# Widening the scale of the split fp16 attention operands, with matching changes to the size factors, row maxima, band offset and exponential

A Trainium2 kernel in raw Bass, reviewed for correctness before it was run.

## The reference

~~~python
import numpy as np
import jax
import jax.numpy as jnp
def _softmax(x, axis=-1):
    return jax.nn.softmax(x, axis=axis)
def _gelu(x):
    return jax.nn.gelu(x, approximate=True)
def _silu(x):
    return jax.nn.silu(x)
def _sigmoid(x):
    return jax.nn.sigmoid(x)
def _layernorm(x, axis=-1, eps=1e-05):
    m = jnp.mean(x, axis=axis, keepdims=True)
    v = jnp.var(x, axis=axis, keepdims=True)
    return (x - m) / jnp.sqrt(v + eps)
def _scatter_add(tgt, idx, src, axis=0):
    return tgt.at[idx].add(src)
def _segment_sum(src, seg, n):
    return jax.ops.segment_sum(src, seg, n)
kernel_name = 'mk_prb_d1_jaxref_r4_a04eaa'
def setup_inputs(seed: int=0):
    np.random.seed(seed)
    _w = jnp.asarray
    def _L0_attn_setup():
        import jax, jax.numpy as jnp
        import numpy as np
        B, L, E, H, WINDOW = (4, 256, 256, 16, 4)
        D = E // H
        SCALING = D ** (-0.5)
        def _get_relative_embeddings(emb, length):
            pad_length = max(length - (WINDOW + 1), 0)
            if pad_length > 0:
                emb = jnp.pad(emb, ((0, 0), (pad_length, pad_length), (0, 0)))
            start = max(WINDOW + 1 - length, 0)
            return emb[:, start:start + 2 * length - 1]
        def _rel_to_abs(x):
            bh, length, _ = x.shape
            x = jnp.pad(x, ((0, 0), (0, 0), (0, 1)))
            xf = x.reshape(bh, length * 2 * length)
            xf = jnp.pad(xf, ((0, 0), (0, length - 1)))
            xfin = xf.reshape(bh, length + 1, 2 * length - 1)
            return xfin[:, :length, length - 1:]
        def _abs_to_rel(x):
            bh, length, _ = x.shape
            x = jnp.pad(x, ((0, 0), (0, 0), (0, length - 1)))
            xf = x.reshape(bh, length * (2 * length - 1))
            xf = jnp.pad(xf, ((0, 0), (length, 0)))
            xfin = xf.reshape(bh, length, 2 * length)
            return xfin[:, :, 1:]
        key = jax.random.key(seed)
        ks = jax.random.split(key, 12)
        s = E ** (-0.5)
        return {'hidden_states': jax.random.normal(ks[0], (B, L, E), dtype=jnp.float32), 'Wq': jax.random.normal(ks[1], (E, E), dtype=jnp.float32) * s, 'bq': jnp.zeros((E,), dtype=jnp.float32), 'Wk': jax.random.normal(ks[2], (E, E), dtype=jnp.float32) * s, 'bk': jnp.zeros((E,), dtype=jnp.float32), 'Wv': jax.random.normal(ks[3], (E, E), dtype=jnp.float32) * s, 'bv': jnp.zeros((E,), dtype=jnp.float32), 'Wo': jax.random.normal(ks[4], (E, E), dtype=jnp.float32) * s, 'bo': jnp.zeros((E,), dtype=jnp.float32), 'emb_rel_k': jax.random.normal(ks[5], (1, 2 * WINDOW + 1, D), dtype=jnp.float32) * SCALING, 'emb_rel_v': jax.random.normal(ks[6], (1, 2 * WINDOW + 1, D), dtype=jnp.float32) * SCALING}
    _L0_attn_in = _L0_attn_setup()
    def _L0_ffn_setup():
        import jax, jax.numpy as jnp
        import numpy as np
        HIDDEN = 256
        FFN = 1024
        NUM_EXPERTS = 8
        TOP_K = 2
        BATCH, SEQ = (2, 512)
        key = jax.random.key(seed)
        ks = jax.random.split(key, 6)
        s_h = 1.0 / np.sqrt(HIDDEN)
        s_f = 1.0 / np.sqrt(FFN)
        return {'hidden_states': jax.random.normal(ks[0], (BATCH, SEQ, HIDDEN), jnp.float32), 'gate_w': jax.random.uniform(ks[1], (HIDDEN, NUM_EXPERTS), jnp.float32, -s_h, s_h), 'gate_b': jax.random.uniform(ks[2], (NUM_EXPERTS,), jnp.float32, -s_h, s_h), 'w1': jax.random.uniform(ks[3], (NUM_EXPERTS, HIDDEN, FFN), jnp.float32, -s_h, s_h), 'w3': jax.random.uniform(ks[4], (NUM_EXPERTS, HIDDEN, FFN), jnp.float32, -s_h, s_h), 'w2': jax.random.uniform(ks[5], (NUM_EXPERTS, FFN, HIDDEN), jnp.float32, -s_f, s_f)}
    _L0_ffn_in = _L0_ffn_setup()
    _d = {'L0_attn_hidden_states': _L0_attn_in['hidden_states'], 'L0_attn_Wq': _L0_attn_in['Wq'], 'L0_attn_bq': _L0_attn_in['bq'], 'L0_attn_Wk': _L0_attn_in['Wk'], 'L0_attn_bk': _L0_attn_in['bk'], 'L0_attn_Wv': _L0_attn_in['Wv'], 'L0_attn_bv': _L0_attn_in['bv'], 'L0_attn_Wo': _L0_attn_in['Wo'], 'L0_attn_bo': _L0_attn_in['bo'], 'L0_attn_emb_rel_k': _L0_attn_in['emb_rel_k'], 'L0_attn_emb_rel_v': _L0_attn_in['emb_rel_v'], 'L0_ffn_gate_w': _L0_ffn_in['gate_w'], 'L0_ffn_gate_b': _L0_ffn_in['gate_b'], 'L0_ffn_w1': _L0_ffn_in['w1'], 'L0_ffn_w3': _L0_ffn_in['w3'], 'L0_ffn_w2': _L0_ffn_in['w2']}
    _x0 = _d['L0_attn_hidden_states']
    _d['L0_attn_hidden_states'] = jax.random.normal(jax.random.fold_in(jax.random.key(seed), 1), (4, 1024, 256), dtype=_x0.dtype)
    del _x0
    return _d
def reference(L0_attn_hidden_states, L0_attn_Wq, L0_attn_bq, L0_attn_Wk, L0_attn_bk, L0_attn_Wv, L0_attn_bv, L0_attn_Wo, L0_attn_bo, L0_attn_emb_rel_k, L0_attn_emb_rel_v, L0_ffn_gate_w, L0_ffn_gate_b, L0_ffn_w1, L0_ffn_w3, L0_ffn_w2):
    def _L0_attn_ref(hidden_states, Wq, bq, Wk, bk, Wv, bv, Wo, bo, emb_rel_k, emb_rel_v):
        import jax, jax.numpy as jnp
        import numpy as np
        B, L, E, H, WINDOW = (4, 256, 256, 16, 4)
        D = E // H
        SCALING = D ** (-0.5)
        def _get_relative_embeddings(emb, length):
            pad_length = max(length - (WINDOW + 1), 0)
            if pad_length > 0:
                emb = jnp.pad(emb, ((0, 0), (pad_length, pad_length), (0, 0)))
            start = max(WINDOW + 1 - length, 0)
            return emb[:, start:start + 2 * length - 1]
        def _rel_to_abs(x):
            bh, length, _ = x.shape
            x = jnp.pad(x, ((0, 0), (0, 0), (0, 1)))
            xf = x.reshape(bh, length * 2 * length)
            xf = jnp.pad(xf, ((0, 0), (0, length - 1)))
            xfin = xf.reshape(bh, length + 1, 2 * length - 1)
            return xfin[:, :length, length - 1:]
        def _abs_to_rel(x):
            bh, length, _ = x.shape
            x = jnp.pad(x, ((0, 0), (0, 0), (0, length - 1)))
            xf = x.reshape(bh, length * (2 * length - 1))
            xf = jnp.pad(xf, ((0, 0), (length, 0)))
            xfin = xf.reshape(bh, length, 2 * length)
            return xfin[:, :, 1:]
        bsz, tgt_len, _ = hidden_states.shape
        def shape(t):
            return t.reshape(bsz, tgt_len, H, D).transpose(0, 2, 1, 3).reshape(bsz * H, tgt_len, D)
        q = shape((hidden_states @ Wq + bq) * SCALING)
        k = shape(hidden_states @ Wk + bk)
        v = shape(hidden_states @ Wv + bv)
        src_len = k.shape[1]
        attn_weights = jnp.einsum('btd,bsd->bts', q, k)
        rel_k = _get_relative_embeddings(emb_rel_k, src_len)
        rel_logits = jnp.einsum('btd,md->btm', q, rel_k[0])
        attn_weights = attn_weights + _rel_to_abs(rel_logits)
        attn_probs = jax.nn.softmax(attn_weights, axis=-1)
        attn_output = jnp.einsum('bts,bsd->btd', attn_probs, v)
        rel_v = _get_relative_embeddings(emb_rel_v, src_len)
        rel_weights = _abs_to_rel(attn_probs)
        attn_output = attn_output + jnp.einsum('btm,md->btd', rel_weights, rel_v[0])
        out = attn_output.reshape(bsz, H, tgt_len, D).transpose(0, 2, 1, 3).reshape(bsz, tgt_len, E)
        return out @ Wo + bo
    def _L0_ffn_ref(hidden_states, gate_w, gate_b, w1, w3, w2):
        import jax, jax.numpy as jnp
        import numpy as np
        HIDDEN = 256
        FFN = 1024
        NUM_EXPERTS = 8
        TOP_K = 2
        BATCH, SEQ = (2, 512)
        B, S, D = hidden_states.shape
        T = B * S
        x = hidden_states.reshape(T, D)
        logits = x @ gate_w + gate_b
        probs = jax.nn.softmax(logits.astype(jnp.float32), axis=-1)
        top_w, top_idx = jax.lax.top_k(probs, TOP_K)
        top_w = top_w / jnp.sum(top_w, axis=-1, keepdims=True)
        combine = jnp.zeros((T, NUM_EXPERTS), jnp.float32)
        combine = combine.at[jnp.arange(T)[:, None], top_idx].set(top_w)
        combine = combine.astype(x.dtype)
        h = jax.nn.silu(jnp.einsum('td,edf->tef', x, w1)) * jnp.einsum('td,edf->tef', x, w3)
        out_e = jnp.einsum('tef,efd->ted', h, w2)
        out = jnp.einsum('ted,te->td', out_e, combine)
        return out.reshape(B, S, D)
    x = L0_attn_hidden_states
    xn = _layernorm(x, axis=-1)
    x = x + _L0_attn_ref(xn, L0_attn_Wq, L0_attn_bq, L0_attn_Wk, L0_attn_bk, L0_attn_Wv, L0_attn_bv, L0_attn_Wo, L0_attn_bo, L0_attn_emb_rel_k, L0_attn_emb_rel_v) + _L0_ffn_ref(xn, L0_ffn_gate_w, L0_ffn_gate_b, L0_ffn_w1, L0_ffn_w3, L0_ffn_w2)
    return x
_drawn_inputs = setup_inputs
def setup_inputs(seed=0):
    import zlib
    import numpy as np
    out = dict(_drawn_inputs(seed))
    spreads = {'L0_attn_bq': (0.0, 0.8),
     'L0_attn_bk': (0.0, 0.8),
     'L0_attn_bv': (0.0, 0.1),
     'L0_attn_bo': (0.0, 0.1)}
    factors = {'L0_attn_emb_rel_k': 8.0, 'L0_attn_emb_rel_v': 8.0, 'L0_ffn_gate_b': 3.805}
    for name, (base, spread) in spreads.items():
        noise = np.random.default_rng([zlib.crc32(name.encode()), seed]).standard_normal(out[name].shape)
        drawn = base * np.exp(spread * noise) if base else spread * noise
        out[name] = jnp.asarray(drawn.astype(out[name].dtype))
    for name, factor in factors.items():
        out[name] = (out[name] * factor).astype(out[name].dtype)
    return out
~~~

## The kernel before

This version passed the check below.

Parts that the change does not touch are left out, as marked.

~~~python
import concourse.bass as bass
from concourse import mybir
from contextlib import ExitStack
F32 = mybir.dt.float32
BF16 = mybir.dt.bfloat16
F16 = mybir.dt.float16
ALU = mybir.AluOpType
ACT = mybir.ActivationFunctionType
AX = mybir.AxisListType
P = 128
NB, L, E = 4, 1024, 256
H, D = 16, 16
T = NB * L
NT = T // P
TB = L // P
KC = E // P
CH = 512
NC = T // CH
CT = CH // P
W = 4
NM = 2 * W + 1
HG = 4
NG = NB * H // HG
VW = 32
PARTS = 2
Q_PARTS = (0, 0, 1)
K_PARTS = (1, 0, 0)
ROWS = len(Q_PARTS) * D
MROWS = 2
SIDE = P // 2
STACK = SIDE + MROWS
ONE = 2.0 ** 15
REACH = 2.0 ** 27
BW = P + 2 * W
X = 8
F = 1024
FC = F // P
TS = 2 * P
XE = E + 4
NS = 2 * T // TS + X - 1
N_ZERO = NS * TS // P // 6
FAR = -1e30
LOW = -3e38
HIDE = L + (TB - 1) * P
EPS = 1e-5
def after(eng, sem, value):
    if not (isinstance(value, int) and value <= 0):
        eng.wait_ge(sem, value)
def scratch(nc):
    def dram(name, shape, dt):
        return nc.dram_tensor(name, shape, dt, kind="Internal").ap()
    return dict(
        xn=dram("xn_rows", [T, E], F32),
        q=dram("q_rows", [T, E], F32),
        k=dram("k_rows", [W + T + W, E], F32),
        v=dram("v_rows", [W + T + W, E], F32),
        vx=dram("vx_rows", [T, H * VW], F32),
        sq=dram("q_parts", [PARTS, NB, H // HG, HG, D, L], F16),
        sk=dram("k_parts", [PARTS, NB, H // HG, HG, D, L], F16),
        xs=dram("slot_rows", [NS * TS, XE], F32),
        moe=dram("expert_sums", [T + P, E], F32),
    )
def norm_and_project(nc, c, dr, x, Wq, bq, Wk, bk, Wv, bv, rel_k, gate_w, gate_b, band, dst, meta, spare, table, iota_e, slot_expert, size, w1, w3, wsum):
    with ExitStack() as ctx:
        def sb(name, shape, dt=F32):
            return ctx.enter_context(nc.sbuf_tensor("a_" + name, shape, dt))
        def ps(name, shape, dt=F32):
            return ctx.enter_context(nc.psum_tensor("a_" + name, shape, dt))
        def sem(name):
            return ctx.enter_context(nc.semaphore("a_" + name))
        w = {n: sb("w" + n, [P, KC, E]) for n in "qkv"}
        bcol = sb("bcol", [P, 2, KC])
        gw = sb("gw", [P, KC, X])
        gb = sb("gb", [P, X])
        bvb = sb("bvb", [P, E])
        relk = sb("relk", [P, NM])
        hmask = sb("hmask", [P, 8])
# ... lines 78 to 117 left out
        N_LOAD = 3 + 2 + 2 + 1 + 8 + 2
        RELW = NM * H
        RG = RELW + X
# ... lines 121 to 128 left out
        with nc.Block() as block:
# ... lines 130 to 200 left out
            def _(dve):
                def normed(n):
                    STEPS = 4
                    def link(ins, k):
                        ins.then_inc(dchain, 1)
                        dve.wait_ge(dchain, n * STEPS + k)
                    dve.wait_ge(x_in, 16 * (n + 1))
                    for i in range(CT - 1):
                        nc.vector.bn_stats(st[:, i, :], xt[:, i, :])
                    link(nc.vector.bn_stats(st[:, CT - 1, :], xt[:, CT - 1, :]), 1)
                    nc.vector.tensor_tensor(mv[:, 0, :], st[:, :, 1], st[:, :, 4], ALU.add)
                    nc.vector.tensor_tensor(mv[:, 1, :], st[:, :, 1], st[:, :, 4], ALU.subtract)
                    link(nc.vector.tensor_tensor(mv[:, 2, :], st[:, :, 2], st[:, :, 5], ALU.add), 2)
                    nc.vector.tensor_scalar(mv[:, 0, :], mv[:, 0, :], 0.5, None, ALU.mult)
                    nc.vector.tensor_scalar(mv[:, 2, :], mv[:, 2, :], 1.0 / E, EPS, ALU.mult, ALU.add)
                    link(nc.vector.scalar_tensor_tensor(out=mv[:, 1, :], in0=mv[:, 1, :], scalar=0.25, in1=mv[:, 1, :],
                                                        op0=ALU.mult, op1=ALU.mult), 3)
                    nc.vector.tensor_tensor(std[:], mv[:, 1, :], mv[:, 2, :], ALU.add).then_inc(var_ok, 1)
                    dve.wait_ge(std_ok, n + 1)
                    link(nc.vector.reciprocal(rstd[:], std[:]), 4)
                    after(dve, tp_ok, n)
                    after(dve, st_xn, 16 * n)
# ... lines 223 to 238 left out
                def relative(n):
                    dve.wait_ge(rel_ok, n + 1)
                    for i in range(CT):
                        o = (i % 2) * RG
                        nc.vector.tensor_tensor(logits[:, n * CT + i, :], pv[:, i // 2, o + RELW:o + RG], gb[:], ALU.add)
                        src = pv[:, i // 2, o:o + RELW].rearrange("p (c m h) -> p c m h", c=2, m=NM)
                        for k in range(KC):
                            last = nc.vector.tensor_tensor(
                                band[:, n * CT + i, :, k * 8:(k + 1) * 8], src[:, k, :, :],
                                c["edge"][:, n * CT + i, :].rearrange("p (m o) -> p m o", o=1).broadcast_to([P, NM, 8]),
                                ALU.add)
                    last.then_inc(rel_out, 1)
                def chunk(n, u, b):
                    if not isinstance(n, int) or n + 1 < NC:
                        normed(n + 1)
                    values(n)
                    dve.wait_ge(part_ok[0], n + 1)
                    after(dve, st_part[1], 16 * 2 * KC * n)
                    for a in range(2):
                        rows = slice(a * KC, (a + 1) * KC)
                        last = nc.vector.scalar_tensor_tensor(out=part[1][:, rows, :], in0=qkT[:, rows, :], scalar=size[:, a:a + 1],
                                                              in1=part[0][:, rows, :], op0=ALU.mult, op1=ALU.subtract)
                    last.then_inc(part_ok[1], 1)
                    relative(n)
                def sizes():
                    steps = [0]
                    def then(ins):
                        steps[0] += 1
                        ins.then_inc(size_ok, 1)
                        dve.wait_ge(size_ok, steps[0])
                    dve.wait_ge(square_ok, 2)
                    dve.wait_ge(norm_ok, 1)
                    then(nc.vector.scalar_tensor_tensor(out=bound[:], in0=pv[:, 0, :].rearrange("p (a e) -> p a e", a=2),
                                                        scalar=float(E), in1=bound[:], op0=ALU.mult, op1=ALU.add))
                    nc.vector.tensor_reduce(most[:, 2:3], pv[:, 1, 0:NM], AX.X, ALU.max)
                    then(nc.vector.tensor_reduce(most[:, 0:2], bound[:], AX.X, ALU.max))
                    nc.vector.tensor_scalar(most[:, 0:1], most[:, 0:1], 2.0 / D, 1e-6, ALU.mult, ALU.max)
                    then(nc.vector.scalar_tensor_tensor(out=most[:, 3:4], in0=most[:, 1:2], scalar=2.0, in1=most[:, 2:3],
                                                        op0=ALU.mult, op1=ALU.add))
                    nc.vector.tensor_scalar(most[:, 1:2], most[:, 3:4], 2.0, 1e-6, ALU.mult, ALU.max).then_inc(most_ok, 1)
                    dve.wait_ge(root_ok, 1)
                    then(nc.vector.reciprocal(most[:, 2:4], most[:, 0:2]))
                    nc.vector.tensor_tensor(size[:, 0:1], most[:, 1:2], most[:, 2:3], ALU.mult)
                    nc.vector.tensor_tensor(size[:, 1:2], most[:, 0:1], most[:, 3:4], ALU.mult)
                    then(nc.vector.tensor_tensor(size[:, 2:3], most[:, 2:3], most[:, 3:4], ALU.mult))
                    then(nc.vector.tensor_scalar(size[:, 2:3], size[:, 2:3], REACH, 1.0, ALU.mult, ALU.min))
                    nc.vector.tensor_scalar(size[:, 2:3], size[:, 2:3], float(D) ** -0.5, None, ALU.mult).then_inc(most_ok, 1)
                normed(0)
                sizes()
                dve.wait_ge(w_in, 16 * N_LOAD)
                dve.wait_ge(const_ok, 3)
                chunks(dve, chunk)
            @block.scalar
            def _(act):
                def root(n):
                    act.wait_ge(var_ok, n + 1)
                    nc.scalar.activation(std[:], std[:], ACT.Sqrt).then_inc(std_ok, 1)
                def keep_normed(n, u):
                    act.wait_ge(tp_ok, n + 1)
                    for k in range(KC):
                        last = nc.scalar.copy(xnT[:, u, k, :], pT[:, k, :])
                    last.then_inc(xnT_ok, 1)
                def chunk(n, u, b):
                    more = not isinstance(n, int) or n + 1 < NC
                    load_weights(n)
                    if more:
                        root(n + 1)
                    act.wait_ge(qk_ok, n + 1)
                    after(act, part_ok[1], n)
                    for a in range(2 * KC):
                        last = nc.scalar.activation(qkT[:, a, :], pqk[:, a, :], ACT.Identity,
                                                    bias=bcol[:, a // KC, a % KC:a % KC + 1],
                                                    scale=size[:, 2:3] if a < KC else 1.0)
                    last.then_inc(qkT_ok, 1)
                    act.wait_ge(qkT_ok, n + 1)
                    after(act, st_part[0], 16 * 2 * KC * n)
                    for a in range(2):
                        rows = slice(a * KC, (a + 1) * KC)
                        last = nc.scalar.activation(part[0][:, rows, :], qkT[:, rows, :], ACT.Copy, scale=size[:, a:a + 1])
                    last.then_inc(part_ok[0], 1)
                    if more:
                        keep_normed(n + 1, 1 - u)
                    act.wait_ge(rows_ok, n + 1)
                    after(act, st_rows, 32 * n)
                    for i in range(2):
                        last = nc.scalar.copy(qrow[:, 2 * i:2 * i + 2, :],
                                              pqk[:, i, :].rearrange("p (i e) -> p i e", i=2))
                    last.then_inc(qrow_ok, 1)
                    for i in range(2):
# ... lines 328 to 349 left out
                act.wait_ge(most_ok, 2)
                nc.scalar.activation(size[:, 0:2], size[:, 0:2], ACT.Sqrt)
                nc.scalar.activation(bcol[:, 0, :], bcol[:, 0, :], ACT.Copy, scale=size[:, 2:3]).then_inc(bias_ok, 1)
                act.wait_ge(bias_ok, 1)
                chunks(act, chunk)
# ... lines 355 to 412 left out
def attention(nc, c, dr, band, bmax, neg, oa, dst, meta, spare):
    XS = 2 * TB * HG
    PIECES, FOLDS = 3, 4
    MLEAD = 9
    QUOTA = 52
    X1 = TB * HG
    B1, B2, BP = 2, 3, 4
    with ExitStack() as ctx:
        def sb(name, shape, dt=F32):
            return ctx.enter_context(nc.sbuf_tensor("t_" + name, shape, dt))
        def ps(name, shape, dt=F32):
            return ctx.enter_context(nc.psum_tensor("t_" + name, shape, dt))
        def sem(name):
            return ctx.enter_context(nc.semaphore("t_" + name))
# ... lines 427 to 431 left out
        vx = sb("vx", [P, 2, TB, HG * VW])
        pr = sb("pr", [P, BP, HG, CH])
        mx = sb("mx", [P, HG, TB])
        seen = sb("seen", [P, 2, L], BF16)
        mb = sb("mb", [P, HG, TB])
        mparts = sb("mparts", [P, 4, HG, TB], F16)
        mt = sb("mt", [2 * HG * TB, P], F16)
# ... lines 439 to 449 left out
        s1 = ps("s1", [P, B1, L])
        s2 = ps("s2", [P, B2, CH])
        po = ps("po", [P, CH])
        in1, in2, vin, ones_ok = sems("in1_"), sems("in2_"), sems("vin"), sem("ones_ok")
        zeros_ok = sem("zeros_ok")
        s1_ok, mx_ok, chain, mparts_ok, mt_ps_ok, mt_ok, m_in = (
            sem("s1_ok"), sem("mx_ok"), sem("chain"), sem("mparts_ok"), sem("mt_ps_ok"), sem("mt_ok"), sem("m_in"))
        s2_ok, exp_ok, pv_ok, ot_ok, otT_ok, oa_ok = (
            sem("s2_ok"), sem("exp_ok"), sem("pv_ok"), sem("ot_ok"), sem("otT_ok"), sem("oa_ok"))
        sq = dr["sq"].rearrange("s b g h d c -> (b g) s d h c")
        sk = dr["sk"].rearrange("s b g h d c -> (b g) s d h c")
        N_STACK = 2 * ROWS // D
        vd = dr["vx"].rearrange("(b i p) (g v) -> b g p i v", p=P, i=TB, v=HG * VW)
        def turn(u, n):
            return (u * XS + n) % B2
        def freed(g, u, n):
            return g * XS + n - 2 + (1 if u == 0 and n < 2 else 0)
        def value_turn(k):
            half, i = k // TB, k % TB
            return half * TB * HG + max((12, 13, 14)[i] if i < 3 else 0, HG * (i + 1) + 2)
        def far_pieces(tile, half):
            pieces = []
            for r in range(2):
                first = tile * P + r * SIDE - W
                a, b = max(first, half * CH), min(first + SIDE + 2 * W, half * CH + CH)
                if a < b:
                    pieces.append((r, a - half * CH, b - a, a - (tile * P - W)))
# ... lines 477 to 482 left out
        with nc.Block() as block:
# ... lines 484 to 539 left out
            def _(pool):
                for u in range(2):
                    nc.gpsimd.memset(ks[SIDE:STACK, u], ONE).then_inc(ones_ok, 1)
                pool.wait_ge(ones_ok, 2)
                nc.gpsimd.memset(zero[:], 0.0).then_inc(zero_ok, 1)
# ... lines 545 to 575 left out
                def send(t):
# ... lines 577 to 584 left out
                    for k in range(2):
                        nc.gpsimd.indirect_dma_start(
                            out=dr["xs"], out_offset=bass.IndirectOffsetOnAxis(ap=dst[:, t, k:k + 1], axis=0),
                            in_=xn[:, m % 2, t % CT, :], in_offset=None).then_inc(sent[m % 2], 16)
                load_rows(0)
                load_rows(1)
# ... lines 591 to 596 left out
                for t in range(TB, NT):
                    pool.wait_ge(mparts_ok, (t - TB) // 2 + 1)
                    products(t, t % 2, t // 2)
                    fold(t, t % 2)
# ... lines 601 to 608 left out
            def _(pe):
# ... lines 610 to 620 left out
                def pass2(g, u, n):
                    half, i, h, bank = n // (TB * HG), n // HG % TB, n % HG, turn(u, n)
                    after(pe, exp_ok, freed(g, u, n))
                    far = far_pieces(i, half)
                    last = nc.tensor.matmul(s2[:, bank, :], ks[highs, u, h, i * P:(i + 1) * P],
                                            qs[highs, u, h, half * CH:(half + 1) * CH],
                                            start=True, stop=not far, tile_position=(SIDE, 0))
                    for x, (r, a, m, j) in enumerate(far):
                        last = nc.tensor.matmul(s2[:, bank, a:a + m], c["eye"][SIDE:P, r, :], c["far"][SIDE:P, r, j:j + m],
                                                start=False, stop=(x == len(far) - 1), tile_position=(SIDE, 0))
                    last.then_inc(s2_ok, 1)
                def values(g, u, k):
                    half, i = k // TB, k % TB
                    pe.wait_ge(exp_ok, g * XS + HG * (k + 1))
                    if i == 0:
                        after(pe, oa_ok, 2 * g + half)
                    for h in range(HG):
                        last = nc.tensor.matmul(po[h * VW:(h + 1) * VW, :], vx[:, u, i, h * VW:(h + 1) * VW],
                                                pr[:, k % BP, h, :], start=(i == 0), stop=(i == TB - 1),
                                                tile_position=(0, h * VW))
                    last.then_inc(pv_ok, 1)
# ... lines 642 to 646 left out
                def maximum_rows(g):
                    pe.wait_ge(mparts_ok, g + 1)
                    nc.tensor.transpose(s1[:, 0, 0:P // 2].bitcast(F16), mparts[:].rearrange("p j h i -> p (j h i)"),
                                        c["ident16"][:]).then_inc(mt_ps_ok, 1)
# ... lines 651 to 682 left out
                group(NG - 1, 1, NG // 2, more=False)
                values(NG - 1, 1, 2 * TB - 1)
                output_rows(NG - 1, 1)
            @block.vector
            def _(dve):
                CHAIN = 3
                bmax_v = bmax[:].rearrange("p (b i) (g h) -> p b g h i", i=TB, h=HG)
                neg_v = neg[:].rearrange("p (b i) (g h) -> p b g h i", i=TB, h=HG)
                def channel_sums(t, u, piece):
                    M = NM // PIECES
                    if piece == 0:
                        dve.wait_ge(mul_ok, t + 1)
                        after(dve, band_ok, t - 1)
                    nc.vector.tensor_reduce(
                        dot[:, u, piece * M * H:(piece + 1) * M * H],
                        kw[:, u, piece * M * E:(piece + 1) * M * E].rearrange("p (q d) -> p q d", d=D),
                        AX.X, ALU.add).then_inc(part_ok, 1)
                def band_maximum(t):
                    dve.wait_ge(band_ok, t + 1)
                    nc.vector.tensor_reduce(bmax[:, t, :], band[:, t, :, :].rearrange("p m h -> p h m"),
                                            AX.X, ALU.max).then_inc(bmax_ok, 1)
                def maxima(b, v):
                    def link(ins, k):
                        ins.then_inc(chain, 1)
                        dve.wait_ge(chain, g * CHAIN + k)
                    g, u = NG // NB * b + v, v % 2
                    g0 = g == 0
                    for n in range(X1):
                        h, i, buf = n // TB, n % TB, n % B1
                        if g0 and n % HG > 0:
                            channel_sums(n // HG, n // HG % 2, n % HG - 1)
                        elif g0 and n // HG > 1:
                            band_maximum(n // HG - 2)
                        elif not g0 and n in (X1 // 2, X1 - 4) and TB + 2 * (g - 1) < NT:
                            band_maximum(TB + 2 * (g - 1) + (0 if n == X1 // 2 else 1))
                        dve.wait_ge(s1_ok, g * X1 + n + 1)
                        nc.vector.tensor_tensor_reduce(
                            out=seen[:, buf, :], in0=s1[:, buf, :], in1=c["hide"][:, (TB - 1 - i) * P:(TB - 1 - i) * P + L],
                            scale=1.0, scalar=LOW, op0=ALU.add, op1=ALU.max, accum_out=mx[:, h, i:i + 1]).then_inc(mx_ok, 1)
                    if g0:
                        band_maximum(TB - 2)
                        band_maximum(TB - 1)
                    dve.wait_ge(mx_ok, (g + 1) * X1)
                    dve.wait_ge(bmax_ok, TB * (b + 1))
                    link(nc.vector.tensor_tensor(mb[:], mx[:], bmax_v[:, b, v], ALU.max), 1)
                    link(nc.vector.tensor_scalar(mparts[:, 0], mb[:], -1.0 / ONE, None, ALU.mult), 2)
                    link(nc.vector.scalar_tensor_tensor(out=mparts[:, 1], in0=mb[:], scalar=-1.0 / ONE, in1=mparts[:, 0],
                                                        op0=ALU.mult, op1=ALU.subtract), 3)
                    nc.vector.tensor_tensor(neg_v[:, b, v], mparts[:, 0], mparts[:, 1], ALU.add).then_inc(mparts_ok, 1)
                nc.vector.memset(mparts[:], 0.0).then_inc(zeros_ok, 1)
                dve.wait_ge(zeros_ok, 1)
                for b in range(NB):
                    for v in range(NG // NB):
                        maxima(b, v)
                dve.wait_ge(mparts_ok, NG)
                nc.vector.tensor_scalar(neg[:], neg[:], ONE, None, ALU.mult).then_inc(mparts_ok, 1)
                dve.wait_ge(mparts_ok, NG + 1)
                nc.vector.tensor_tensor(band[:], band[:], neg[:].rearrange("p n (o h) -> p n o h", o=1).broadcast_to(
                    [P, NT, NM, H]), ALU.add)
            @block.scalar
            def _(act):
                def copy_sums(g, half):
                    act.wait_ge(pv_ok, 2 * TB * g + TB * (half + 1))
                    nc.scalar.copy(ot[:], po[:]).then_inc(ot_ok, 1)
                oa_v = oa[:].rearrange("p (b s i) (g h) v -> p b s g i h v", i=CT, s=2, h=HG)
                def keep_rows(b, v, half):
                    act.wait_ge(otT_ok, 2 * (NG // NB * b + v) + half + 1)
                    nc.scalar.copy(oa_v[:, b, half, v],
                                   po[:].rearrange("p (i h v) -> p i h v", h=HG, v=VW)[:, :, :, 0:D + 1]).then_inc(oa_ok, 1)
                def keep_maximum(g):
                    act.wait_ge(mt_ps_ok, g + 1)
                    after(act, m_in, 16 * MROWS * g)
                    nc.scalar.copy(mt[:], s1[0:2 * HG * TB, 0, 0:P // 2].bitcast(F16)).then_inc(mt_ok, 1)
                def exps(b, v, before=None):
                    g, u = NG // NB * b + v, v % 2
                    for n in range(XS):
                        k = n // HG
                        act.wait_ge(s2_ok, g * XS + n + 1)
                        if n % HG == 0:
                            after(act, pv_ok, g * 2 * TB + k - BP + 1)
                        nc.scalar.activation(pr[:, k % BP, n % HG], s2[:, turn(u, n)], ACT.Exp).then_inc(exp_ok, 1)
                        if n == 3 and before:
                            copy_sums(g - 1, 1)
                        if n == 8 and before:
                            keep_rows(*before, 1)
                        if n == TB * HG + 3:
                            copy_sums(g, 0)
                        if n == TB * HG + 8:
                            keep_rows(b, v, 0)
                        if n == XS - MLEAD + 1 and not (isinstance(b, int) and g == NG - 1):
                            keep_maximum(g + 1)
                final = NG // NB - 1
                keep_maximum(0)
                exps(0, 0)
                for v in range(1, final + 1):
                    exps(0, v, (0, v - 1))
                with act.Fori(1, NB - 1) as b:
                    exps(b, 0, (b - 1, final))
                    for v in range(1, final + 1):
                        exps(b, v, (b, v - 1))
                for v in range(final + 1):
                    exps(NB - 1, v, (NB - 1, v - 1) if v else (NB - 2, final))
                copy_sums(NG - 1, 1)
                keep_rows(NB - 1, final, 1)
def route(nc, block, ctx, logits, logits_ok, psum, dst, meta, spare, table, iota_e, slot_expert):
    I32 = mybir.dt.int32
    def sb(name, shape, dt=F32):
        return ctx.enter_context(nc.sbuf_tensor("r_" + name, shape, dt))
    def sem(name):
        return ctx.enter_context(nc.semaphore("r_" + name))
    KMAX = T // TS
    iota_k = sb("iota_k", [P, KMAX])
    iota_s = sb("iota_s", [P, NS])
    iota_i = sb("iota_i", [P, NS], I32)
    tri = sb("tri", [P, P], BF16)
    ones = sb("ones", [P, P], BF16)
    m = sb("m", [P, 2, NT])
    eq = sb("eq", [P, NT, X])
    cand = sb("cand", [P, NT, X])
    first = sb("first", [P, 2, NT])
    hot = sb("hot", [P, 2, NT, X])
    rest = sb("rest", [P, NT, X])
    gap = sb("gap", [P, NT])
    eg = sb("eg", [P, NT])
    sg = sb("sg", [P, NT])
# ... lines 808 to 822 left out
    CONST = 9
# ... lines 824 to 845 left out
    def _(dve):
# ... lines 847 to 852 left out
        dve.wait_ge(logits_ok, NC)
        then(nc.vector.tensor_scalar(iota_k[:], iota_i[:, 0:KMAX], float(TS), None, ALU.mult))
        for k, src in ((0, logits), (1, rest)):
            then(nc.vector.tensor_reduce(m[:, k, :], src[:], AX.X, ALU.max))
            then(nc.vector.tensor_tensor(eq[:], src[:], over_x(m[:, k, :]), ALU.is_equal))
            then(nc.vector.scalar_tensor_tensor(out=cand[:], in0=eq[:], scalar=-float(X), in1=over_n(iota_e[:]),
# ... lines 859 to 890 left out
        then(nc.vector.tensor_tensor(start[:], ends[:, b, :], slots[:], ALU.subtract))
        then(nc.vector.tensor_scalar(start[:], start[:], float(TS), None, ALU.mult))
        then(nc.vector.tensor_tensor(place[:], scan[:, a], total[:], ALU.subtract))
        then(nc.vector.tensor_tensor(place[:], place[:], pc.rearrange("p (n e) -> p n e", e=X), ALU.add))
# ... lines 895 to 905 left out
    def _(act):
        act.wait_ge(gap_ok, 1)
        nc.scalar.activation(eg[:], gap[:], ACT.Exp).then_inc(eg_ok, 1)
    @block.tensor
    def _(pe):
# ... lines 911 to 914 left out
def finish_and_experts(nc, c, dr, x, Wo, bo, rel_v, band, oa, w1, w3, w2, table, iota_e, slot_expert, wsum):
    with ExitStack() as ctx:
        def sb(name, shape, dt=F32):
            return ctx.enter_context(nc.sbuf_tensor("e_" + name, shape, dt))
        def ps(name, shape, dt=F32):
            return ctx.enter_context(nc.psum_tensor("e_" + name, shape, dt))
        def sem(name):
            return ctx.enter_context(nc.semaphore("e_" + name))
        def sems(name):
            return [sem(f"{name}{i}") for i in range(2)]
        ST = TS // P
        LAG = 2
        PA = 3
        XUP, WUP, TINY = 2.0 ** 11, 2.0 ** 14, 1e-30
        NPC = 4
        SPLITS = ((0,), (1,), (2,), (3,), (4, 5), (6,), (7,), ())
# ... lines 931 to 965 left out
        SETUP = 11
        TSLOTS = NT
# ... lines 968 to 1019 left out
        with nc.Block() as block:
# ... lines 1021 to 1050 left out
            def _(pool):
                def put(s, u, k):
# ... lines 1053 to 1056 left out
                    for i in range(ST):
                        if i > 0:
                            pool.wait_ge(y_out[u], 32 * k + 16 * i)
                        nc.gpsimd.indirect_dma_start(
                            out=dr["moe"], out_offset=bass.IndirectOffsetOnAxis(ap=token[:, u, i:i + 1], axis=0),
                            in_=y[:, u, i, :], in_offset=None, compute_op=ALU.add).then_inc(y_out[u], 16)
                def load_tile(t, u):
                    pool.dma_start(vs[:, u].rearrange("p m e -> p (m e)"), windows(t)).then_inc(v_in[u], 16)
# ... lines 1065 to 1099 left out
            def _(pe):
# ... lines 1101 to 1107 left out
                def hidden(s, u, f):
                    before = f - PA if f >= PA else max(g for g in range(FC) if g % PA == f % PA) - FC
                    after(pe, h_ok, s * FC + before + 1)
                    for j in range(2):
# ... lines 1112 to 1180 left out
            def _(act):
                def keep_columns(s, u):
                    act.wait_ge(xt_ps, s + 1)
                    nc.scalar.activation(xh[:, u], px[:], ACT.Copy, scale=XUP).then_inc(xt_ok, 1)
                def split_high(s, u, m, piece):
                    if piece == 0:
# ... lines 1187 to 1189 left out
                    nc.scalar.activation(wh[:, u, m, k, cols], ws[:, m, k, cols], ACT.Copy,
                                         scale=up[:, m, bass.ds(s, 1)]).then_inc(wh_ok, 1)
                def keep_outputs(s, u, k):
                    act.wait_ge(y_ps, s + 1)
                    act.wait_ge(gate_ok, s + 1)
                    after(act, y_out[u], 32 * k)
                    for i in range(ST):
                        last = nc.scalar.activation(y[:, u, i], py[:, i, 0:E], ACT.Copy, scale=gate[:, u, i:i + 1])
                    last.then_inc(y_ok, 1)
                def take_exps(t, u):
# ... lines 1200 to 1208 left out
                def slot(s, u, k, tiles=True):
                    first, final = isinstance(s, int) and s == 0, isinstance(s, int) and s == NS - 1
                    if first:
                        nc.scalar.activation(band[:].rearrange("p n m h -> p (n m h)"),
                                             band[:].rearrange("p n m h -> p (n m h)"), ACT.Exp).then_inc(band_ok, 1)
                        act.wait_ge(band_ok, 1)
                        act.wait_ge(setup, SETUP)
# ... lines 1216 to 1218 left out
                    for f in range(FC):
                        act.wait_ge(a_ok, s * FC + f + 1)
                        after(act, h_ok, s * FC + f - 1)
                        nc.scalar.activation(sg[:, f % 2, :], pa[:, f % PA, 0, :], ACT.Silu,
                                             scale=down[:, 0, bass.ds(s, 1)]).then_inc(g_ok, 1)
                        if not final:
                            for n in SPLITS[f]:
# ... lines 1226 to 1237 left out
            def _(dve):
                BASE, STEPS = 2, 7
                def link(ins):
                    ins.then_inc(chain, 1)
                def linked(t, k):
                    dve.wait_ge(chain, t * STEPS + BASE + k)
                def totals(t, j):
                    dve.wait_ge(e_ok, t + 1)
                    link(nc.vector.tensor_reduce(es[:], e[:, j, :].rearrange("p (m h) -> p h m", h=H), AX.X, ALU.add))
                    linked(t, 1)
                    link(nc.vector.tensor_tensor(z[:], es[:], oa[:, t, :, D], ALU.add))
                    linked(t, 2)
                    link(nc.vector.reciprocal(rz[:], z[:]))
                def window_sum(t, j, part):
                    dve.wait_ge(prod_ok, t + 1)
                    cols = slice(part * P, (part + 1) * P)
                    link(nc.vector.tensor_reduce(o1[:, cols], prod[:, j, :, cols].rearrange("p m e -> p e m"), AX.X, ALU.add))
                def rows(t, j):
                    linked(t, 5)
                    link(nc.vector.tensor_tensor(o2[:].rearrange("p (h d) -> p h d", d=D), o1[:].rearrange("p (h d) -> p h d", d=D),
                                                 oa[:, t, :, 0:D], ALU.add))
                    dve.wait_ge(rv_ok, t + 1)
                    after(dve, att_ok, t)
                    linked(t, 6)
                    link(nc.vector.tensor_tensor(o3[:], o2[:], prow[:, 0, :], ALU.add))
                    linked(t, 7)
                    after(dve, on_ps_ok, t - 1)
# ... lines 1265 to 1281 left out
                def rows_of(s, u, k):
                    dve.wait_ge(x_in[u], 16 * (k + 1))
                    after(dve, y_out[u], 32 * k)
                    nc.vector.tensor_copy(token[:, u], xr[:, u, :, E])
                    nc.vector.tensor_scalar(mine[:, u], xr[:, u, :, E + 3], slot_expert[:, bass.ds(s, 1)], None,
                                            ALU.is_equal).then_inc(row_ok, 1)
                    dve.wait_ge(row_ok, 2 * s + 1)
# ... lines 1289 to 1312 left out
                dve.wait_ge(wt_ok, 1)
                then(nc.vector.tensor_reduce(wmax[:], px[0:2 * X, 0, 0:P], AX.X, ALU.max))
                then(nc.vector.tensor_scalar(diag[:], c["ident"][0:2 * X, 0:2 * X], wmax[:, 0:1], None, ALU.mult))
                dve.wait_ge(wb_ok, 1)
                then(nc.vector.tensor_scalar_max(bound[:].rearrange("p m e -> p (m e)"), px[:, 1, 0:2 * X], TINY))
# ... lines 1318 to 1324 left out
                then(nc.vector.reciprocal(up[:], slot_bound[:]))
                then(nc.vector.tensor_scalar(up[:], up[:], WUP, None, ALU.mult))
                then(nc.vector.tensor_scalar(down[:], slot_bound[:], 1.0 / (WUP * XUP), None, ALU.mult))
                assert steps[0] == SETUP
                columns_low(0, 0)
# ... lines 1330 to 1341 left out
def combine(nc, dr, res, out):
    with ExitStack() as ctx:
        def sb(name, shape, dt=F32):
            return ctx.enter_context(nc.sbuf_tensor("c_" + name, shape, dt))
        def sem(name):
            return ctx.enter_context(nc.semaphore("c_" + name))
# ... lines 1348 to 1368 left out
def constants(nc, c):
    with ExitStack() as ctx:
        made = ctx.enter_context(nc.semaphore("const_made"))
# ... lines 1372 to 1403 left out
def build(nc, x, Wq, bq, Wk, bk, Wv, bv, Wo, bo, rel_k, rel_v, gate_w, gate_b, w1, w3, w2, out, stages=9):
    with ExitStack() as ctx:
        def sb(name, shape, dt=F32):
            return ctx.enter_context(nc.sbuf_tensor(name, shape, dt))
# ... lines 1408 to 1416 left out
        spare = sb("spare", [P, 1])
        size = sb("size", [P, 3])
        table = sb("table", [1, NS], mybir.dt.int32)
        slot_expert = sb("slot_expert", [P, NS])
        iota_e = sb("iota_e", [P, X])
        wsum = sb("wsum", [P, 2 * X])
        with ExitStack() as early:
            def sb_early(name, shape, dt=F32):
                return early.enter_context(nc.sbuf_tensor(name, shape, dt))
            bmax = sb_early("bmax", [P, NT, H])
            neg = sb_early("neg", [P, NT, H])
            c.update(ident16=sb_early("ident16", [P, P], F16), eye=sb_early("eye", [P, 2, P], BF16),
                     far=sb_early("far", [P, 2, BW], BF16), hide=sb_early("hide", [P, HIDE], BF16))
            constants(nc, c)
            norm_and_project(nc, c, dr, x, Wq, bq, Wk, bk, Wv, bv, rel_k, gate_w, gate_b, band, dst, meta, spare, table, iota_e, slot_expert, size, w1, w3, wsum)
            if stages < 2: return
            if stages == 2: return
            attention(nc, c, dr, band, bmax, neg, oa, dst, meta, spare)
            if stages < 4: return
        finish_and_experts(nc, c, dr, x, Wo, bo, rel_v, band, oa, w1, w3, w2, table, iota_e, slot_expert, wsum)
        combine(nc, dr, oa[:].rearrange("p n h v -> p n (h v)")[:, :, 0:E], out)
_INS = ['L0_attn_hidden_states', 'L0_attn_Wq', 'L0_attn_bq', 'L0_attn_Wk', 'L0_attn_bk', 'L0_attn_Wv', 'L0_attn_bv',
        'L0_attn_Wo', 'L0_attn_bo', 'L0_attn_emb_rel_k', 'L0_attn_emb_rel_v', 'L0_ffn_gate_w', 'L0_ffn_gate_b',
        'L0_ffn_w1', 'L0_ffn_w3', 'L0_ffn_w2']
def kernel(**inputs):
# ... lines 1442 to 1446 left out
    for name in _INS:
        a = _np.ascontiguousarray(inputs[name])
        arrays[f"in_{name}_dram"] = a
        args.append(nc.dram_tensor(f"in_{name}_dram", a.shape, mybir.dt.from_np(a.dtype), kind="ExternalInput").ap())
    args.append(nc.dram_tensor("out_0_dram", (NB, L, E), F32, kind="ExternalOutput").ap())
# ... lines 1452 to 1455 left out
~~~

## The change

The fp16 parts of q and k are each enlarged by `SPREAD` so that scores in PSUM stand 16 times higher. The two-part fp16 row maximum then loses less to the bottom of the fp16 range. `REACH` shrinks by the same square so that the q parts keep their old upper limit. The factor is taken out again where the scores are used: the band maximum is raised before the comparison, `neg` is brought back by `ONE / SPREAD ** 2`, and the exponential is given `scale=SPREAD ** -2`.

~~~diff
--- before.py
+++ after.py
@@ -29,9 +29,10 @@
 MROWS = 2
 SIDE = P // 2
 STACK = SIDE + MROWS
 ONE = 2.0 ** 15
-REACH = 2.0 ** 27
+SPREAD = 4.0
+REACH = 2.0 ** 27 / SPREAD ** 2
 BW = P + 2 * W
 X = 8
 F = 1024
 FC = F // P
@@ -279,8 +280,9 @@
                     dve.wait_ge(root_ok, 1)
                     then(nc.vector.reciprocal(most[:, 2:4], most[:, 0:2]))
                     nc.vector.tensor_tensor(size[:, 0:1], most[:, 1:2], most[:, 2:3], ALU.mult)
                     nc.vector.tensor_tensor(size[:, 1:2], most[:, 0:1], most[:, 3:4], ALU.mult)
+                    nc.vector.tensor_scalar(size[:, 0:2], size[:, 0:2], SPREAD ** 2, None, ALU.mult)
                     then(nc.vector.tensor_tensor(size[:, 2:3], most[:, 2:3], most[:, 3:4], ALU.mult))
                     then(nc.vector.tensor_scalar(size[:, 2:3], size[:, 2:3], REACH, 1.0, ALU.mult, ALU.min))
                     nc.vector.tensor_scalar(size[:, 2:3], size[:, 2:3], float(D) ** -0.5, None, ALU.mult).then_inc(most_ok, 1)
                 normed(0)
@@ -723,9 +725,10 @@
                         band_maximum(TB - 2)
                         band_maximum(TB - 1)
                     dve.wait_ge(mx_ok, (g + 1) * X1)
                     dve.wait_ge(bmax_ok, TB * (b + 1))
-                    link(nc.vector.tensor_tensor(mb[:], mx[:], bmax_v[:, b, v], ALU.max), 1)
+                    link(nc.vector.scalar_tensor_tensor(out=mb[:], in0=bmax_v[:, b, v], scalar=SPREAD ** 2, in1=mx[:],
+                                                        op0=ALU.mult, op1=ALU.max), 1)
                     link(nc.vector.tensor_scalar(mparts[:, 0], mb[:], -1.0 / ONE, None, ALU.mult), 2)
                     link(nc.vector.scalar_tensor_tensor(out=mparts[:, 1], in0=mb[:], scalar=-1.0 / ONE, in1=mparts[:, 0],
                                                         op0=ALU.mult, op1=ALU.subtract), 3)
                     nc.vector.tensor_tensor(neg_v[:, b, v], mparts[:, 0], mparts[:, 1], ALU.add).then_inc(mparts_ok, 1)
@@ -734,9 +737,9 @@
                 for b in range(NB):
                     for v in range(NG // NB):
                         maxima(b, v)
                 dve.wait_ge(mparts_ok, NG)
-                nc.vector.tensor_scalar(neg[:], neg[:], ONE, None, ALU.mult).then_inc(mparts_ok, 1)
+                nc.vector.tensor_scalar(neg[:], neg[:], ONE / SPREAD ** 2, None, ALU.mult).then_inc(mparts_ok, 1)
                 dve.wait_ge(mparts_ok, NG + 1)
                 nc.vector.tensor_tensor(band[:], band[:], neg[:].rearrange("p n (o h) -> p n o h", o=1).broadcast_to(
                     [P, NT, NM, H]), ALU.add)
             @block.scalar
@@ -759,9 +762,10 @@
                         k = n // HG
                         act.wait_ge(s2_ok, g * XS + n + 1)
                         if n % HG == 0:
                             after(act, pv_ok, g * 2 * TB + k - BP + 1)
-                        nc.scalar.activation(pr[:, k % BP, n % HG], s2[:, turn(u, n)], ACT.Exp).then_inc(exp_ok, 1)
+                        nc.scalar.activation(pr[:, k % BP, n % HG], s2[:, turn(u, n)], ACT.Exp,
+                                             scale=SPREAD ** -2).then_inc(exp_ok, 1)
                         if n == 3 and before:
                             copy_sums(g - 1, 1)
                         if n == 8 and before:
                             keep_rows(*before, 1)
~~~

## The check

The check is the build for the chip, then a run in the instruction-level simulator with its race detector on. The run must end, and the outputs must be finite and agree with the reference within bounds. The ways it can end:

A. it passes
B. a data race: two accesses to the same memory (SBUF, PSUM or DRAM) that nothing orders, a PSUM bank conflict among them
C. a semaphore race: a wait that different increments can meet, or an increment or clear that is not ordered with a wait and can change what the wait sees
D. deadlock or hang: instructions wait on each other for ever, whether the build finds the cycle, the simulator stops, or the run times out
E. NaN or inf turns up in an output or on the way
F. wrong values: finite, but they differ from the reference by more than the check allows
G. a read of memory that was never written or still holds another tile's data, or an access out of bounds
H. the build refuses the kernel: no space, an operand or instruction that the hardware rules do not allow, or a check of the builder such as low-precision accumulation
I. the chip stops the program with an error

## The review, before the run

**Size factors on the Vector engine (least trusted).** In `sizes()` the order is now:

- `tensor_tensor(size[:, 0:1], most[:, 1:2], most[:, 2:3], ALU.mult)`
- `tensor_tensor(size[:, 1:2], most[:, 0:1], most[:, 3:4], ALU.mult)`
- new: `tensor_scalar(size[:, 0:2], size[:, 0:2], SPREAD ** 2, None, ALU.mult)`

The new instruction reads both columns that the two before it write, and writes them back in place. Neither writer carries an increment, and no `wait_ge` stands in between. The last wait before them is the one inside `then(nc.vector.reciprocal(most[:, 2:4], ...))`, which is met before either column is written. The next wait comes inside the `then` on `size[:, 2:3]`, after the read.

Program order on one engine is not enough. The Trainium skill's "VectorE: DVE Perf Modes" says that a Vector read straight after a Vector write needs a semaphore, and that the pipeline drain does not make the result visible.

In the old code the two products were independent and only ScalarE read them, after `most_ok` reached 2. They needed no wait of their own then. Everywhere else shown, a dependent Vector step gets one: `link` in `normed`, `link` in `maxima`, `then` on the first two `size[:, 2:3]` steps, and `mparts_ok` before `neg` is read. The read of `size[:, 1:2]` is the sharpest case, because its writer is the instruction directly in front. Column 0 has one operation between write and read, but no semaphore either. A race detector should report this pair.

**Hand-over to ScalarE.** `act.wait_ge(most_ok, 2)` follows an increment on a later Vector instruction, behind two `then` waits. The in-place Sqrt therefore comes after the new multiply. It gives 4 times the old factor, as intended. This is safe.

**Counts.** The new size step adds no increment, so `size_ok` and `steps` still agree. In `maxima` one linked instruction replaces one linked instruction, so `CHAIN = 3` holds. The increments on `mparts_ok` (NG, then NG + 1) and `exp_ok` are unchanged. No new deadlock is visible.

**fp16 range.** The q part's bound was sqrt(2^27), about 11585. It is now 4·sqrt(2^27/16), the same number and below 65504. `ONE` is untouched.

**Score scale.** Both operands grow by 4, so `s1` and `s2` hold 16 times the logit. `bmax` comes from the fp32 q and k rows and the relative terms, which do not use `size[:, 0:2]`, so multiplying it by 16 before the max is right. `mparts` keeps -mb/2^15, and the `ONE` rows restore 16 times the maximum in `s2`. The exponential's 1/16 then yields exp(logit − max). `neg` times 2^15/16 is the true negative maximum, matching the unscaled band. The numerator and the band terms agree.

**Precision.** For a maximum of 20, mb/ONE is now about 0.01. The second part's subnormal step costs about 2^-24·2^15/16 in logit units, which is finer than before.

**Masks.** `FAR = -1e30` divided by 16 still underflows the exponential to zero. The hide mask is compared only in pass 1. No NaN path appears.

**Shapes and operands.** `bmax_v[:, b, v]`, `mx` and `mb` are all [P, HG, TB] fp32 in SBUF. `scalar_tensor_tensor` with an immediate is already used on such views. The order on `mx` and `bmax` is still given by the `mx_ok` and `bmax_ok` waits. `scale=0.0625` is an ordinary activation immediate. Nothing here should fail to build.

**PSUM and buffers.** No bank, tile or buffer rotation changes. The `turn`, `freed` and `pr` reuse waits are as before. There are no new uninitialised reads.

The arithmetic of the rescale is consistent. The missing order on `size[:, 0:2]` is the fault that remains.

Chances: A 7%, B 87%, C 1%, D 1%, E 1%, F 2%, G 0%, H 1%, I 0%.

Forecast: B.

## The result

The version failed with a data race.

~~~text
RaceCondition: Single-core race (core 0)
READ(size) without proper synchronization with prior op WRITE(size) which is DVE instruction #24, but this READ is only synchronized with DVE instructions through #23.
Prior Instruction I-544 : DVE TensorTensor wait:S[a_size_ok]>=4 out=[dt.float32@size_set:[[3, 128], [1, 1]]] in=[dt.float32@a_most_set+1:[[4, 128], [1, 1]], dt.float32@a_most_set+2:[[4, 128], [1, 1]]] op=AluOpType.mult 
Current Instruction I-546 : DVE TensorScalarPtr out=[dt.float32@size_set:[[3, 128], [1, 2]]] in=[dt.float32@size_set:[[3, 128], [1, 2]], 16] op0=AluOpType.mult reverse0=False op1=AluOpType.bypass reverse1=False apply_transpose=False is_tensor_scalar_addr=False is_scalar_tensor_tensor=False is_tensor_tensor_scan=False negate_second_output=False 
~~~

## The repair

A later version passed the same check. Against the failing version:

~~~diff
--- before.py
+++ after.py
@@ -275,20 +275,20 @@
                     then(nc.vector.tensor_reduce(most[:, 0:2], bound[:], AX.X, ALU.max))
                     nc.vector.tensor_scalar(most[:, 0:1], most[:, 0:1], 2.0 / D, 1e-6, ALU.mult, ALU.max)
                     then(nc.vector.scalar_tensor_tensor(out=most[:, 3:4], in0=most[:, 1:2], scalar=2.0, in1=most[:, 2:3],
                                                         op0=ALU.mult, op1=ALU.add))
                     nc.vector.tensor_scalar(most[:, 1:2], most[:, 3:4], 2.0, 1e-6, ALU.mult, ALU.max).then_inc(most_ok, 1)
                     dve.wait_ge(root_ok, 1)
                     then(nc.vector.reciprocal(most[:, 2:4], most[:, 0:2]))
                     nc.vector.tensor_tensor(size[:, 0:1], most[:, 1:2], most[:, 2:3], ALU.mult)
                     nc.vector.tensor_tensor(size[:, 1:2], most[:, 0:1], most[:, 3:4], ALU.mult)
+                    then(nc.vector.tensor_tensor(size[:, 2:3], most[:, 2:3], most[:, 3:4], ALU.mult))
                     nc.vector.tensor_scalar(size[:, 0:2], size[:, 0:2], SPREAD ** 2, None, ALU.mult)
-                    then(nc.vector.tensor_tensor(size[:, 2:3], most[:, 2:3], most[:, 3:4], ALU.mult))
                     then(nc.vector.tensor_scalar(size[:, 2:3], size[:, 2:3], REACH, 1.0, ALU.mult, ALU.min))
                     nc.vector.tensor_scalar(size[:, 2:3], size[:, 2:3], float(D) ** -0.5, None, ALU.mult).then_inc(most_ok, 1)
                 normed(0)
                 sizes()
                 dve.wait_ge(w_in, 16 * N_LOAD)
                 dve.wait_ge(const_ok, 3)
                 chunks(dve, chunk)
             @block.scalar
             def _(act):
~~~

## Why

The fault is the inserted line `nc.vector.tensor_scalar(size[:, 0:2], size[:, 0:2], SPREAD ** 2, None, ALU.mult)` at the place where it stands. It reads the two columns of `size` that the two Vector instructions just before it write. Nothing makes it wait for them.

The waits can be counted in `sizes()`. Each `then` adds one to `size_ok` and waits for the total so far. The four calls up to the reciprocal are `bound`, the reduce into `most[:, 0:2]`, `most[:, 3:4]` and `most[:, 2:4]`, so the wait after the reciprocal is for 4. The tool shows this wait on I-544, as `wait:S[a_size_ok]>=4`. I-544 is the product into `size[:, 0:1]`.

The next product, into `size[:, 1:2]`, and then the new scale, I-546, carry no wait of their own. Neither product increments anything. When I-546 reads, the last thing known to be complete is what size_ok 4 proves. That fits the message: synchronized "through #23", while the write is #24. That #23 is the reciprocal follows from the order of the code; the message does not name it.

The message names only the write of column 0. By the same count the write of column 1 is just as unordered, and it stands closer to the read. No message shows that second pair, so it is a reading of the code.

Before the change the same two products needed no wait. They do not depend on each other. The values they wrote were next taken by ScalarE, in the `ACT.Sqrt` over `size[:, 0:2]`, after `act.wait_ge(most_ok, 2)`. The edit gave them a reader on the Vector engine itself.

The repair swaps two lines. The product into `size[:, 2:3]`, which is wrapped in `then`, now comes directly after the other two products, and the scale follows it. The third product increments `size_ok` to 5 and the engine waits for 5. The tool states its order as "through" an instruction number, so a wait on this later Vector instruction also covers the two products before it. The scale then reads finished values.

After the swap the scale has no wait directly behind it, and needs none there:

- The next instruction touches only `size[:, 2:3]`, which the wait for 5 has covered.
- Its own `then` waits for 6.
- The instruction after that raises `most_ok` to 2, which releases ScalarE. The scale lies before the wait for 6, so ScalarE finds it done.

This orders the accesses and does not merely quiet the check. The number of instructions, increments and waits is unchanged. The repaired version passed the check.

The other edits of the change have nothing to do with the race: `REACH`, the `scalar_tensor_tensor` into `mb`, `ONE / SPREAD ** 2` on `neg`, and `scale=SPREAD ** -2` in the exponential. The repair leaves all of them alone, and its pass shows that the outputs, with the rescale in place, agree with the reference within the bounds. The runs do not settle whether it improved the accuracy.

## On a chip

It could do harm: the Trainium skill's "VectorE: DVE Perf Modes" reports stale data in cases measured on trn2 where a Vector instruction read what the one directly before it wrote without a semaphore, which is the position of `size[:, 1:2]`; stale factors there would spoil the scaling of the attention operands. For `size[:, 0:1]` one instruction stands between, which that page says removed the effect where it was measured. No run on a chip is shown for this kernel.

## The review in hindsight

The review named the right letter, line and cause. The deciding step was to look for the last wait before the inserted instruction: "The last wait before them is the one inside `then(nc.vector.reciprocal(most[:, 2:4], ...))`, which is met before either column is written." The tool says the same, with `wait:S[a_size_ok]>=4` on the first product.

It also explained why the old code passed without a wait at that place, and compared the new line with the `link` and `then` habit around it.

The review called `size[:, 1:2]` the sharpest case, while the tool reported the pair on `size[:, 0:1]`. This is no error: the review said that column 0 lacks a semaphore too. Its finding that the rescale arithmetic is consistent is supported by the pass of the repaired version.

## What to carry to other kernels

When an instruction is inserted into hand-synchronised code, find for each operand the instruction that wrote it last and the wait that proves that write complete, even if writer and reader run on the same engine. Here a group of independent Vector writes shares one increment on its last member, and a new reader must stand after a wait on that increment or on that of a later Vector instruction, or after an explicit drain; do not carry this sharing over to DMAs, which need not complete in the order of issue. Check especially in-place updates of values that formerly went only to another engine: the old wait protects that engine, not the new reader.
